# A change to a kernel

A Trainium2 kernel in Tile for eight cores. Each change is traced through the code before it is run; then its result is given, and at the end why.

## The inputs

From the reference program:

~~~python
kernel_name = 'mk_seq_preln_d1_jaxref_r2_cea20f'
~~~

The reference program's inputs, by name, type and shape, before any split over the cores:

~~~text
L0_attn_x: bfloat16 [4, 2048, 512]
L0_attn_ocr_context: bfloat16 [4, 1024, 512]
L0_attn_Wq: bfloat16 [512, 512]
L0_attn_bq: bfloat16 [512]
L0_attn_Wk: bfloat16 [512, 512]
L0_attn_bk: bfloat16 [512]
L0_attn_Wv: bfloat16 [512, 512]
L0_attn_bv: bfloat16 [512]
L0_attn_Wo: bfloat16 [512, 512]
L0_attn_bo: bfloat16 [512]
L0_attn_ocr_bias: bfloat16 [512]
L0_ffn_weight: bfloat16 [512, 512]
L0_ffn_bias: bfloat16 [512]
~~~

## The kernel

This version passes the check below.

~~~python
import math
import ml_dtypes
import numpy as np
import concourse.bass as bass
from concourse import mybir
BF = mybir.dt.bfloat16
F32 = mybir.dt.float32
I32 = mybir.dt.int32
AF = mybir.ActivationFunctionType
ALU = mybir.AluOpType
AX = mybir.AxisListType
PSUM = bass.MemoryType.PSUM
D = 512
SCALE = 1.0 / math.sqrt(32.0)
BAND = 0.1
EPS = 1e-5
def input_shard_spec():
    return {}
def _band_table():
    m = np.ones((128, 132), np.float32)
    for k in range(128):
        m[k, k:k + 5] = math.exp(BAND)
    return m.astype(ml_dtypes.bfloat16)
def _edge_table():
    t = np.ones((8, 128, 4), np.float32)
    e = math.exp(BAND)
    for r in range(8):
        if r % 2 == 0:
            t[r, 0, 0] = t[r, 0, 1] = t[r, 1, 1] = e
        else:
            t[r, 126, 2] = t[r, 127, 2] = t[r, 127, 3] = e
    return t.reshape(1024, 4).astype(ml_dtypes.bfloat16)
def kernel(tc, ins, outs):
    nc = tc.nc
    out = outs[0][:].flatten_outer_dims()
    xf = ins["L0_attn_x"][:].flatten_outer_dims()
    pid = nc.partition_id()
    ident_d = nc.inline_tensor(np.eye(128, dtype=ml_dtypes.bfloat16), name="ident_c")
    band_d = nc.inline_tensor(_band_table(), name="band_c")
    edge_d = nc.inline_tensor(_edge_table(), name="edge_c")
    from contextlib import ExitStack
    with ExitStack() as st:
        cp = st.enter_context(tc.tile_pool(name="const", bufs=1))
        big = st.enter_context(tc.tile_pool(name="big", bufs=1))
        wk = st.enter_context(tc.tile_pool(name="work", bufs=2))
        ep = st.enter_context(tc.tile_pool(name="exp", bufs=3))
        sps = st.enter_context(tc.tile_pool(name="sps", bufs=2, space=PSUM))
        ops = st.enter_context(tc.tile_pool(name="ops", bufs=1, space=PSUM))
        mps = st.enter_context(tc.tile_pool(name="mps", bufs=2, space=PSUM))
        ident = cp.tile([128, 128], BF, name="ident")
        nc.gpsimd.dma_start(out=ident[:], in_=ident_d[:, :])
        other = (pid // 2) * 2048 + (1 - pid % 2) * 1024
        xt = []
        def load_x(t):
            x_t = big.tile([128, D], BF, name=f"x{t}")
            off = pid * 1024 + t * 128 if t < 8 else other + (t - 8) * 128
            nc.sync.dma_start(out=x_t[:], in_=xf[bass.ds(off, 128), :])
            xt.append(x_t)
        wrow = {}
        def load_w(nm, a):
            w = wk.tile([128, D], BF, name="wraw", bufs=12)
            src = ins["L0_ffn_weight" if nm == "f" else f"L0_attn_W{nm}"]
            nc.gpsimd.dma_start(out=w[:], in_=src[a * 128:(a + 1) * 128, :])
            wrow[nm, a] = w
        for nm in "kqv":
            load_w(nm, 0)
        for t in range(16):
            load_x(t)
        def col(nm, key):
            b = cp.tile([128, 4], BF, name=nm)
            nc.gpsimd.dma_start(out=b[:], in_=ins[key][:].rearrange("(g p) -> p g", p=128))
            return b
        def rowb(nm, key):
            b = cp.tile([128, D], BF, name=nm)
            nc.gpsimd.dma_start(out=b[:], in_=ins[key][:].partition_broadcast(128))
            return b
        bq = col("bq", "L0_attn_bq")
        ob = col("ob", "L0_attn_ocr_bias")
        bk = col("bk", "L0_attn_bk")
        bv = rowb("bv", "L0_attn_bv")
        bo = rowb("bo", "L0_attn_bo")
        fb = rowb("fb", "L0_ffn_bias")
        band = cp.tile([128, 132], BF, name="band")
        nc.gpsimd.dma_start(out=band[:], in_=band_d[:, :])
        edge = cp.tile([128, 4], BF, name="edge")
        nc.gpsimd.dma_start(out=edge[:], in_=edge_d[bass.ds(pid * 128, 128), :])
        for nm in "kqvof":
            for a in range(4):
                if (nm, a) not in wrow:
                    load_w(nm, a)
        ones = cp.tile([128, 32], BF, name="ones")
        nc.vector.memset(ones[:], 1.0)
        mhalf = cp.tile([128, 1], F32, name="mhalf")
        nc.vector.memset(mhalf[:], -0.5)
        bqf = cp.tile([128, 4], F32, name="bqf")
        nc.vector.tensor_tensor(bqf[:], bq[:], ob[:], op=ALU.add)
        bkf = cp.tile([128, 4], F32, name="bkf")
        nc.vector.tensor_copy(bkf[:], bk[:])
        WT = {nm: big.tile([128, 4, D], BF, name=f"WT{nm}") for nm in "kqvof"}
        hT = big.tile([128, 4, 2048], BF, name="hT")
        KT = big.tile([128, 4, 2048], BF, name="KT")
        QT = big.tile([128, 4, 1024], BF, name="QT")
        V = big.tile([128, 16, D], BF, name="V")
        OT = big.tile([128, 4, 1024], BF, name="OT")
        def transpose4(src, dst, eng):
            ps = mps.tile([128, 4, 128], BF, name="tps", tag="m")
            for i in range(4):
                nc.tensor.transpose(ps[:, i, :], src[:, i * 128:(i + 1) * 128], ident[:])
            if eng == "a":
                nc.scalar.copy(dst, ps[:])
            else:
                nc.vector.tensor_copy(dst, ps[:])
        def wt_block(nm, a, eng="v", src=None):
            transpose4(wrow[nm, a] if src is None else src, WT[nm][:, :, a * 128:(a + 1) * 128], eng)
        def stats(src, tag):
            s6 = wk.tile([128, 6], F32, name="s6" + tag)
            nc.vector.bn_stats(s6[:], src)
            mv = wk.tile([128, 2], F32, name="mv" + tag)
            nc.vector.bn_aggr(mv[:], s6[:])
            ve = wk.tile([128, 1], F32, name="ve" + tag)
            nc.vector.tensor_scalar(ve[:], mv[:, 1:2], EPS, None, op0=ALU.add)
            rs = wk.tile([128, 1], F32, name="rs" + tag)
            nc.gpsimd.tensor_tensor(rs[:], ve[:], mhalf[:], op=ALU.pow)
            return mv, rs
        def ln_tile(t, eng="v"):
            mv, rs = stats(xt[t][:], "a")
            h = wk.tile([128, D], BF, name="h", bufs=3)
            nc.vector.tensor_scalar(h[:], xt[t][:], mv[:, 0:1], rs[:], op0=ALU.subtract, op1=ALU.mult)
            transpose4(h, hT[:, :, t * 128:(t + 1) * 128], eng)
        def proj_T(nm, g, b, dst, bias):
            ps = mps.tile([128, 512], F32, name="pps", tag="m")
            for i in range(4):
                nc.tensor.matmul(ps[:], WT[nm][:, i, g * 128:(g + 1) * 128], hT[:, i, b * 512:(b + 1) * 512],
                                 start=(i == 0), stop=(i == 3))
            nc.vector.tensor_scalar(dst[:, g, b * 512:(b + 1) * 512], ps[:], bias[:, g:g + 1], None, op0=ALU.add)
        def proj_V(g, b):
            ps = mps.tile([128, 4, 128], F32, name="vps", tag="m")
            for tt in range(4):
                t = b * 4 + tt
                for i in range(4):
                    nc.tensor.matmul(ps[:, tt, :], hT[:, i, t * 128:(t + 1) * 128], WT["v"][:, i, g * 128:(g + 1) * 128],
                                     start=(i == 0), stop=(i == 3))
            nc.vector.tensor_tensor(V[:, b * 4:(b + 1) * 4, g * 128:(g + 1) * 128], ps[:],
                                    bv[:, g * 128:(g + 1) * 128].unsqueeze(1).to_broadcast([128, 4, 128]), op=ALU.add)
        def attn_kt(c, g, kt, O, Dn):
            E = ep.tile([128, 4, 512], BF, name="E")
            for hp in range(2):
                S = sps.tile([128, 2, 512], F32, name="S")
                for j in range(2):
                    hh = hp * 2 + j
                    nc.tensor.matmul(S[:, j, :], KT[32 * hh:32 * hh + 32, g, kt * 128:(kt + 1) * 128],
                                     QT[32 * hh:32 * hh + 32, g, c * 512:(c + 1) * 512], start=True, stop=True)
                nc.scalar.activation(E[:, hp * 2:hp * 2 + 2, :], S[:], AF.Exp, scale=SCALE)
            if kt < 8:
                lo = max(kt * 128 - 2, c * 512)
                hi = min(kt * 128 + 130, c * 512 + 512)
                if lo < hi:
                    o = lo - (kt * 128 - 2)
                    sl = E[:, :, lo - c * 512:hi - c * 512]
                    nc.vector.tensor_tensor(sl, sl, band[:, o:o + hi - lo].unsqueeze(1).to_broadcast([128, 4, hi - lo]),
                                            op=ALU.mult)
            if kt == 8 and c == 1:
                sl = E[:, :, 510:512]
                nc.vector.tensor_tensor(sl, sl, edge[:, 0:2].unsqueeze(1).to_broadcast([128, 4, 2]), op=ALU.mult)
            if kt == 15 and c == 0:
                sl = E[:, :, 0:2]
                nc.vector.tensor_tensor(sl, sl, edge[:, 2:4].unsqueeze(1).to_broadcast([128, 4, 2]), op=ALU.mult)
            for hh in range(4):
                nc.tensor.matmul(O[32 * hh:32 * hh + 32, :], V[:, kt, g * 128 + hh * 32:g * 128 + hh * 32 + 32], E[:, hh, :],
                                 start=(kt == 0), stop=(kt == 15))
            for hh in range(4):
                nc.tensor.matmul(Dn[32 * hh:32 * hh + 32, :], ones[:], E[:, hh, :], start=(kt == 0), stop=(kt == 15))
        def attn_fin(c, g, O, Dn):
            rc = wk.tile([128, 512], F32, name="rc")
            nc.vector.reciprocal(rc[:], Dn[:])
            nc.vector.tensor_tensor(OT[:, g, c * 512:(c + 1) * 512], O[:], rc[:], op=ALU.mult)
        def quant(src, dst, tag):
            s3 = src.rearrange("p (b k) -> p b k", k=32)
            am = wk.tile([128, 16], F32, name="am" + tag)
            nc.vector.tensor_reduce(am[:], s3, axis=AX.X, op=ALU.max, apply_absolute_value=True)
            sc = wk.tile([128, 16], F32, name="sc" + tag)
            nc.vector.tensor_scalar(sc[:], am[:], 1.0 / 7.5, 1e-30, op0=ALU.mult, op1=ALU.max)
            inv = wk.tile([128, 16], F32, name="inv" + tag)
            nc.vector.reciprocal(inv[:], sc[:])
            y = wk.tile([128, 16, 32], F32, name="y" + tag)
            nc.vector.tensor_tensor(y[:], s3, inv[:].unsqueeze(2).to_broadcast([128, 16, 32]), op=ALU.mult)
            m = wk.tile([128, 16, 32], F32, name="m" + tag)
            nc.vector.tensor_scalar(m[:].bitcast(I32), y[:].bitcast(I32), 0x7F800000, None, op0=ALU.bitwise_and)
            nc.vector.tensor_scalar(m[:], m[:], 1.0, 1.5 * 2.0 ** 20, op0=ALU.max, op1=ALU.mult)
            nc.vector.tensor_tensor(y[:], y[:], m[:], op=ALU.add)
            nc.vector.tensor_tensor(y[:], y[:], m[:], op=ALU.subtract)
            nc.vector.tensor_tensor(dst.rearrange("p (b k) -> p b k", k=32), y[:],
                                    sc[:].unsqueeze(2).to_broadcast([128, 16, 32]), op=ALU.mult)
        def ffn_tile(t, ob_t):
            A = mps.tile([128, 512], F32, name="aps", tag="m")
            for g in range(4):
                nc.tensor.matmul(A[:], OT[:, g, t * 128:(t + 1) * 128], WT["o"][:, g, :], start=(g == 0), stop=(g == 3))
            xb = wk.tile([128, D], F32, name="xb")
            nc.gpsimd.tensor_tensor(xb[:], xt[t][:], bo[:], op=ALU.add)
            x1 = wk.tile([128, D], F32, name="x1")
            nc.vector.tensor_tensor(x1[:], A[:], xb[:], op=ALU.add)
            mv, rs = stats(x1[:], "f")
            h2 = wk.tile([128, D], F32, name="h2")
            nc.vector.tensor_scalar(h2[:], x1[:], mv[:, 0:1], rs[:], op0=ALU.subtract, op1=ALU.mult)
            x1b = wk.tile([128, D], F32, name="x1b")
            nc.gpsimd.tensor_tensor(x1b[:], x1[:], fb[:], op=ALU.add)
            xd = wk.tile([128, D], BF, name="xd")
            quant(h2[:], xd[:], "f")
            xdT = wk.tile([128, 4, 128], BF, name="xdT")
            transpose4(xd, xdT[:], "v")
            F = mps.tile([128, 512], F32, name="fps", tag="m")
            for i in range(4):
                nc.tensor.matmul(F[:], xdT[:, i, :], WT["f"][:, i, :], start=(i == 0), stop=(i == 3))
            nc.vector.tensor_tensor(ob_t[:], F[:], x1b[:], op=ALU.add)
        wt_block("k", 0, "a")
        wt_block("q", 0, "a")
        wt_block("v", 0, "a")
        for t in range(4):
            ln_tile(t, "a" if t % 2 else "v")
        gp = st.enter_context(tc.tile_pool(name="gather", bufs=2))
        ov = out.rearrange("(r t p) f -> p r t f", r=8, p=128)
        def send_tile(t):
            mine = gp.tile([128, D], BF, name="mine")
            ffn_tile(t, mine)
            every = gp.tile([128, 8, D], BF, name="every")
            with tc.collective(replica_groups=[list(range(8))], shared_outs=[every[:]], sems=1) as cc:
                (recv,) = cc.sems
                inc = cc.remote_dma_broadcast_einops(every[:], mine[:], remote_sem=recv, repeat="R p f -> S p R f")
                cc.wait_inc(recv, inc, acquire=[every[:]])
            nc.sync.dma_start(out=ov[:, :, t, :], in_=every[:])
        for c in range(2):
            for g in range(4):
                O = ops.tile([128, 512], F32, name="O")
                Dn = ops.tile([128, 512], F32, name="Dn")
                if c == 0:
                    proj_T("q", g, 0, QT, bqf)
                for b in range(4):
                    if c == 0 and g == 0 and b > 0:
                        for t in range(4 * b, 4 * b + 4):
                            ln_tile(t)
                    if c == 0:
                        proj_T("k", g, b, KT, bkf)
                        proj_V(g, b)
                    for kt in range(4 * b, 4 * b + 4):
                        attn_kt(c, g, kt, O, Dn)
                if c == 0:
                    proj_T("q", g, 1, QT, bqf)
                    if g < 3:
                        for nm in "kqv":
                            wt_block(nm, g + 1)
                    wt_block("o", g)
                    wd = wk.tile([128, D], BF, name="wd")
                    quant(wrow["f", g][:], wd[:], "w")
                    wt_block("f", g, src=wd)
                attn_fin(c, g, O, Dn)
            for tt in range(4):
                send_tile(c * 4 + tt)
~~~

## The check

Each version is built for the chip and then run in the instruction-level simulator with its race detector on. The run must end, and the outputs must be finite and agree with the reference within bounds. A version can fail by a data race, a semaphore race, a deadlock, NaN or inf, wrong values, a read of memory that it has not written, or a refusal by the build. The simulator fills memory that was never written with NaN and refuses most reads of bytes that still belong to an earlier tile. Tile gives a tile its slot at its first write; tiles of one tag take their slots in the order in which the code first writes them, while other ready work may be reordered; a deadlock over slots is found when the kernel is built.

## Change 1, to the kernel above

~~~diff
--- before.py
+++ after.py
@@ -1,4 +1,6 @@
 import math
+from collections import deque
+from contextlib import ExitStack
 import ml_dtypes
 import numpy as np
 import concourse.bass as bass
@@ -35,223 +37,393 @@
     out = outs[0][:].flatten_outer_dims()
     xf = ins["L0_attn_x"][:].flatten_outer_dims()
     pid = nc.partition_id()
+    other = (pid // 2) * 2048 + (1 - pid % 2) * 1024
     ident_d = nc.inline_tensor(np.eye(128, dtype=ml_dtypes.bfloat16), name="ident_c")
     band_d = nc.inline_tensor(_band_table(), name="band_c")
     edge_d = nc.inline_tensor(_edge_table(), name="edge_c")
-    from contextlib import ExitStack
+    ENG = mybir.EngineType
     with ExitStack() as st:
         cp = st.enter_context(tc.tile_pool(name="const", bufs=1))
         big = st.enter_context(tc.tile_pool(name="big", bufs=1))
         wk = st.enter_context(tc.tile_pool(name="work", bufs=2))
-        ep = st.enter_context(tc.tile_pool(name="exp", bufs=3))
-        sps = st.enter_context(tc.tile_pool(name="sps", bufs=2, space=PSUM))
+        ep = st.enter_context(tc.tile_pool(name="exp", bufs=4))
+        gp = st.enter_context(tc.tile_pool(name="gather", bufs=2))
+        sps = st.enter_context(tc.tile_pool(name="sps", bufs=3, space=PSUM))
         ops = st.enter_context(tc.tile_pool(name="ops", bufs=1, space=PSUM))
-        mps = st.enter_context(tc.tile_pool(name="mps", bufs=2, space=PSUM))
-        ident = cp.tile([128, 128], BF, name="ident")
-        nc.gpsimd.dma_start(out=ident[:], in_=ident_d[:, :])
-        other = (pid // 2) * 2048 + (1 - pid % 2) * 1024
-        xt = []
+        mps = st.enter_context(tc.tile_pool(name="mps", bufs=1, space=PSUM))
+        xt = {}
         def load_x(t):
             x_t = big.tile([128, D], BF, name=f"x{t}")
             off = pid * 1024 + t * 128 if t < 8 else other + (t - 8) * 128
             nc.sync.dma_start(out=x_t[:], in_=xf[bass.ds(off, 128), :])
-            xt.append(x_t)
+            xt[t] = x_t
         wrow = {}
-        def load_w(nm, a):
-            w = wk.tile([128, D], BF, name="wraw", bufs=12)
+        def load_w(nm, a, eng):
+            w = wk.tile([128, D], BF, name="wraw", bufs=14)
             src = ins["L0_ffn_weight" if nm == "f" else f"L0_attn_W{nm}"]
-            nc.gpsimd.dma_start(out=w[:], in_=src[a * 128:(a + 1) * 128, :])
+            eng.dma_start(out=w[:], in_=src[a * 128:(a + 1) * 128, :])
             wrow[nm, a] = w
+        ident = cp.tile([128, 128], BF, name="ident")
+        nc.scalar.dma_start(out=ident[:], in_=ident_d[:, :])
         for nm in "kqv":
-            load_w(nm, 0)
-        for t in range(16):
+            load_w(nm, 0, nc.scalar)
+        for t in range(8):
             load_x(t)
         def col(nm, key):
             b = cp.tile([128, 4], BF, name=nm)
-            nc.gpsimd.dma_start(out=b[:], in_=ins[key][:].rearrange("(g p) -> p g", p=128))
+            nc.scalar.dma_start(out=b[:], in_=ins[key][:].rearrange("(g p) -> p g", p=128))
             return b
         def rowb(nm, key):
             b = cp.tile([128, D], BF, name=nm)
-            nc.gpsimd.dma_start(out=b[:], in_=ins[key][:].partition_broadcast(128))
+            nc.sync.dma_start(out=b[:], in_=ins[key][:].partition_broadcast(128))
             return b
         bq = col("bq", "L0_attn_bq")
         ob = col("ob", "L0_attn_ocr_bias")
         bk = col("bk", "L0_attn_bk")
         bv = rowb("bv", "L0_attn_bv")
+        band = cp.tile([128, 132], BF, name="band")
+        nc.sync.dma_start(out=band[:], in_=band_d[:, :])
+        edge = cp.tile([128, 4], BF, name="edge")
+        nc.sync.dma_start(out=edge[:], in_=edge_d[bass.ds(pid * 128, 128), :])
+        for t in range(8, 16):
+            load_x(t)
         bo = rowb("bo", "L0_attn_bo")
         fb = rowb("fb", "L0_ffn_bias")
-        band = cp.tile([128, 132], BF, name="band")
-        nc.gpsimd.dma_start(out=band[:], in_=band_d[:, :])
-        edge = cp.tile([128, 4], BF, name="edge")
-        nc.gpsimd.dma_start(out=edge[:], in_=edge_d[bass.ds(pid * 128, 128), :])
-        for nm in "kqvof":
+        for a in range(1, 4):
+            for nm in "kqv":
+                load_w(nm, a, nc.sync)
+        for nm in "of":
             for a in range(4):
-                if (nm, a) not in wrow:
-                    load_w(nm, a)
+                load_w(nm, a, nc.sync)
         ones = cp.tile([128, 32], BF, name="ones")
         nc.vector.memset(ones[:], 1.0)
         mhalf = cp.tile([128, 1], F32, name="mhalf")
         nc.vector.memset(mhalf[:], -0.5)
         bqf = cp.tile([128, 4], F32, name="bqf")
-        nc.vector.tensor_tensor(bqf[:], bq[:], ob[:], op=ALU.add)
         bkf = cp.tile([128, 4], F32, name="bkf")
-        nc.vector.tensor_copy(bkf[:], bk[:])
+        nc.gpsimd.tensor_tensor(bqf[:], bq[:], ob[:], op=ALU.add)
+        nc.gpsimd.tensor_copy(bkf[:], bk[:])
         WT = {nm: big.tile([128, 4, D], BF, name=f"WT{nm}") for nm in "kqvof"}
         hT = big.tile([128, 4, 2048], BF, name="hT")
         KT = big.tile([128, 4, 2048], BF, name="KT")
         QT = big.tile([128, 4, 1024], BF, name="QT")
         V = big.tile([128, 16, D], BF, name="V")
         OT = big.tile([128, 4, 1024], BF, name="OT")
-        def transpose4(src, dst, eng):
-            ps = mps.tile([128, 4, 128], BF, name="tps", tag="m")
+        acc = [big.tile([128, 512], F32, name=f"acc{c}") for c in range(4)]
+        def misc(shape, dt, pro=False):
+            if pro:
+                return sps.tile(shape, dt, name="pm", tag="S")
+            return mps.tile(shape, dt, name="mm", tag="m")
+        def copy(dst, src, eng):
+            (nc.scalar.copy if eng == "a" else nc.vector.tensor_copy)(dst, src)
+        def transpose4(src, dst, eng="v", pro=False):
+            ps = misc([128, 4, 128], BF, pro)
             for i in range(4):
                 nc.tensor.transpose(ps[:, i, :], src[:, i * 128:(i + 1) * 128], ident[:])
-            if eng == "a":
-                nc.scalar.copy(dst, ps[:])
-            else:
-                nc.vector.tensor_copy(dst, ps[:])
-        def wt_block(nm, a, eng="v", src=None):
-            transpose4(wrow[nm, a] if src is None else src, WT[nm][:, :, a * 128:(a + 1) * 128], eng)
-        def stats(src, tag):
-            s6 = wk.tile([128, 6], F32, name="s6" + tag)
+            copy(dst, ps[:], eng)
+        def wt_block(nm, a, eng="v", src=None, pro=False):
+            transpose4(wrow[nm, a] if src is None else src, WT[nm][:, :, a * 128:(a + 1) * 128], eng, pro)
+        def stats(src, tag, bufs=2):
+            s6 = wk.tile([128, 6], F32, name="s6" + tag, bufs=bufs)
             nc.vector.bn_stats(s6[:], src)
-            mv = wk.tile([128, 2], F32, name="mv" + tag)
+            mv = wk.tile([128, 2], F32, name="mv" + tag, bufs=bufs)
             nc.vector.bn_aggr(mv[:], s6[:])
-            ve = wk.tile([128, 1], F32, name="ve" + tag)
-            nc.vector.tensor_scalar(ve[:], mv[:, 1:2], EPS, None, op0=ALU.add)
-            rs = wk.tile([128, 1], F32, name="rs" + tag)
+            ve = wk.tile([128, 1], F32, name="ve" + tag, bufs=bufs)
+            nc.gpsimd.tensor_scalar(ve[:], mv[:, 1:2], EPS, None, op0=ALU.add)
+            rs = wk.tile([128, 1], F32, name="rs" + tag, bufs=bufs)
             nc.gpsimd.tensor_tensor(rs[:], ve[:], mhalf[:], op=ALU.pow)
             return mv, rs
-        def ln_tile(t, eng="v"):
-            mv, rs = stats(xt[t][:], "a")
+        ln = {}
+        def ln_a(t):
+            ln[t] = stats(xt[t][:], "a", bufs=4)
+        def ln_b(t, eng="v", pro=False):
+            mv, rs = ln.pop(t)
             h = wk.tile([128, D], BF, name="h", bufs=3)
             nc.vector.tensor_scalar(h[:], xt[t][:], mv[:, 0:1], rs[:], op0=ALU.subtract, op1=ALU.mult)
-            transpose4(h, hT[:, :, t * 128:(t + 1) * 128], eng)
-        def proj_T(nm, g, b, dst, bias):
-            ps = mps.tile([128, 512], F32, name="pps", tag="m")
-            for i in range(4):
-                nc.tensor.matmul(ps[:], WT[nm][:, i, g * 128:(g + 1) * 128], hT[:, i, b * 512:(b + 1) * 512],
+            transpose4(h, hT[:, :, t * 128:(t + 1) * 128], eng, pro)
+        cur = {}
+        def proj_T(nm, g, lo, n, part, pro=False, eng="v"):
+            dst, bias = (QT, bqf) if nm == "q" else (KT, bkf)
+            if part in (0, None):
+                cur[nm] = misc([128, 512], F32, pro)
+            ps = cur[nm]
+            for i in ((0, 1) if part == 0 else (2, 3) if part == 1 else range(4)):
+                nc.tensor.matmul(ps[:, :n], WT[nm][:, i, g * 128:(g + 1) * 128], hT[:, i, lo:lo + n],
                                  start=(i == 0), stop=(i == 3))
-            nc.vector.tensor_scalar(dst[:, g, b * 512:(b + 1) * 512], ps[:], bias[:, g:g + 1], None, op0=ALU.add)
-        def proj_V(g, b):
-            ps = mps.tile([128, 4, 128], F32, name="vps", tag="m")
-            for tt in range(4):
-                t = b * 4 + tt
+            if part != 0:
+                if eng == "a":
+                    nc.scalar.activation(dst[:, g, lo:lo + n], ps[:, :n], AF.Identity, bias=bias[:, g:g + 1])
+                else:
+                    nc.vector.tensor_scalar(dst[:, g, lo:lo + n], ps[:, :n], bias[:, g:g + 1], None, op0=ALU.add)
+        def proj_V(g, t0, n, part, pro=False):
+            if part in (0, None):
+                cur["v"] = misc([128, 4, 128], F32, pro)
+            ps = cur["v"]
+            rng = range(n) if part is None else range(n // 2) if part == 0 else range(n // 2, n)
+            for tt in rng:
                 for i in range(4):
-                    nc.tensor.matmul(ps[:, tt, :], hT[:, i, t * 128:(t + 1) * 128], WT["v"][:, i, g * 128:(g + 1) * 128],
-                                     start=(i == 0), stop=(i == 3))
-            nc.vector.tensor_tensor(V[:, b * 4:(b + 1) * 4, g * 128:(g + 1) * 128], ps[:],
-                                    bv[:, g * 128:(g + 1) * 128].unsqueeze(1).to_broadcast([128, 4, 128]), op=ALU.add)
-        def attn_kt(c, g, kt, O, Dn):
-            E = ep.tile([128, 4, 512], BF, name="E")
+                    nc.tensor.matmul(ps[:, tt, :], hT[:, i, (t0 + tt) * 128:(t0 + tt + 1) * 128],
+                                     WT["v"][:, i, g * 128:(g + 1) * 128], start=(i == 0), stop=(i == 3))
+            if part != 0:
+                nc.vector.tensor_tensor(V[:, t0:t0 + n, g * 128:(g + 1) * 128], ps[:, :n, :],
+                                        bv[:, g * 128:(g + 1) * 128].unsqueeze(1).to_broadcast([128, n, 128]), op=ALU.add)
+        Es, Ss = {}, {}
+        units = [(c, 0, kp, kp == 0, kp == 3, "A") for c in range(4) for kp in range(4)]
+        units += [(c, 0, kp, kp == 4, kp == 7, "B") for c in range(4) for kp in range(4, 8)]
+        units += [(c, 1, kp, kp == 0, kp == 7, "") for c in range(4) for kp in range(8)]
+        units += [(c, g, kp, kp == 0, kp == 7, "") for c in range(4) for g in (2, 3) for kp in range(8)]
+        NU = len(units)
+        def qk(u):
+            c, g, kp = units[u][:3]
             for hp in range(2):
-                S = sps.tile([128, 2, 512], F32, name="S")
-                for j in range(2):
-                    hh = hp * 2 + j
-                    nc.tensor.matmul(S[:, j, :], KT[32 * hh:32 * hh + 32, g, kt * 128:(kt + 1) * 128],
-                                     QT[32 * hh:32 * hh + 32, g, c * 512:(c + 1) * 512], start=True, stop=True)
-                nc.scalar.activation(E[:, hp * 2:hp * 2 + 2, :], S[:], AF.Exp, scale=SCALE)
-            if kt < 8:
-                lo = max(kt * 128 - 2, c * 512)
-                hi = min(kt * 128 + 130, c * 512 + 512)
-                if lo < hi:
+                S = sps.tile([128, 2, 2, 256], F32, name="S", tag="S")
+                Ss[u, hp] = S
+            for k in range(2):
+                for hh in range(4):
+                    nc.tensor.matmul(Ss[u, hh // 2][:, hh % 2, k, :],
+                                     KT[32 * hh:32 * hh + 32, g, (2 * kp + k) * 128:(2 * kp + k + 1) * 128],
+                                     QT[32 * hh:32 * hh + 32, g, c * 256:(c + 1) * 256], start=True, stop=True)
+        def exps(u):
+            E = ep.tile([128, 4, 2, 256], BF, name="E")
+            Es[u] = E
+            for hp in range(2):
+                nc.scalar.activation(E[:, hp * 2:hp * 2 + 2], Ss.pop((u, hp))[:], AF.Exp, scale=SCALE)
+        def bands(u):
+            c, g, kp = units[u][:3]
+            E = Es[u]
+            for k in range(2):
+                kt = 2 * kp + k
+                lo, hi = max(kt * 128 - 2, c * 256), min(kt * 128 + 130, c * 256 + 256)
+                todo = []
+                if kt < 8 and lo < hi:
                     o = lo - (kt * 128 - 2)
-                    sl = E[:, :, lo - c * 512:hi - c * 512]
-                    nc.vector.tensor_tensor(sl, sl, band[:, o:o + hi - lo].unsqueeze(1).to_broadcast([128, 4, hi - lo]),
-                                            op=ALU.mult)
-            if kt == 8 and c == 1:
-                sl = E[:, :, 510:512]
-                nc.vector.tensor_tensor(sl, sl, edge[:, 0:2].unsqueeze(1).to_broadcast([128, 4, 2]), op=ALU.mult)
-            if kt == 15 and c == 0:
-                sl = E[:, :, 0:2]
-                nc.vector.tensor_tensor(sl, sl, edge[:, 2:4].unsqueeze(1).to_broadcast([128, 4, 2]), op=ALU.mult)
-            for hh in range(4):
-                nc.tensor.matmul(O[32 * hh:32 * hh + 32, :], V[:, kt, g * 128 + hh * 32:g * 128 + hh * 32 + 32], E[:, hh, :],
-                                 start=(kt == 0), stop=(kt == 15))
-            for hh in range(4):
-                nc.tensor.matmul(Dn[32 * hh:32 * hh + 32, :], ones[:], E[:, hh, :], start=(kt == 0), stop=(kt == 15))
-        def attn_fin(c, g, O, Dn):
-            rc = wk.tile([128, 512], F32, name="rc")
-            nc.vector.reciprocal(rc[:], Dn[:])
-            nc.vector.tensor_tensor(OT[:, g, c * 512:(c + 1) * 512], O[:], rc[:], op=ALU.mult)
+                    todo.append((lo - c * 256, hi - c * 256, band[:, o:o + hi - lo]))
+                if kt == 8 and c == 3:
+                    todo.append((254, 256, edge[:, 0:2]))
+                if kt == 15 and c == 0:
+                    todo.append((0, 2, edge[:, 2:4]))
+                for a, b, m in todo:
+                    sl = E[:, :, k, a:b]
+                    nc.vector.tensor_tensor(sl, sl, m.unsqueeze(1).to_broadcast([128, 4, b - a]), op=ALU.mult)
+        def pv(u):
+            c, g, kp, first, last, half = units[u]
+            E = Es.pop(u)
+            if first:
+                cur["o"] = ops.tile([128, 512], F32, name="O")
+            O = cur["o"]
+            for k in range(2):
+                kt = 2 * kp + k
+                for hh in range(4):
+                    nc.tensor.matmul(O[32 * hh:32 * hh + 32, 0:256], V[:, kt, g * 128 + hh * 32:g * 128 + hh * 32 + 32],
+                                     E[:, hh, k, :], start=(first and k == 0), stop=(last and k == 1), skip_group_check=True)
+                for hh in range(4):
+                    nc.tensor.matmul(O[32 * hh:32 * hh + 32, 256:512], ones[:], E[:, hh, k, :],
+                                     start=False, stop=(last and k == 1), skip_group_check=True)
+        dq = deque()
+        def fin(u):
+            c, g, kp, first, last, half = units[u]
+            if not last:
+                return
+            if half == "A":
+                nc.vector.tensor_copy(acc[c][:], cur["o"][:])
+                return
+            if half == "B":
+                od = acc[c]
+                nc.vector.tensor_tensor(od[:], od[:], cur["o"][:], op=ALU.add)
+            else:
+                od = wk.tile([128, 512], F32, name="od")
+                nc.vector.tensor_copy(od[:], cur["o"][:])
+            for q in range(2):
+                dq.append(lambda q=q: nc.vector.reciprocal(od[:, 256 + 128 * q:384 + 128 * q], od[:, 256 + 128 * q:384 + 128 * q]))
+            dq.append(lambda: nc.vector.tensor_tensor(OT[:, g, c * 256:(c + 1) * 256], od[:, 0:256], od[:, 256:512], op=ALU.mult))
         def quant(src, dst, tag):
             s3 = src.rearrange("p (b k) -> p b k", k=32)
             am = wk.tile([128, 16], F32, name="am" + tag)
+            sc = wk.tile([128, 16], F32, name="sc" + tag)
+            inv = wk.tile([128, 16], F32, name="inv" + tag)
+            y = wk.tile([128, 16, 32], F32, name="y" + tag)
+            m = wk.tile([128, 16, 32], F32, name="m" + tag)
             nc.vector.tensor_reduce(am[:], s3, axis=AX.X, op=ALU.max, apply_absolute_value=True)
-            sc = wk.tile([128, 16], F32, name="sc" + tag)
             nc.vector.tensor_scalar(sc[:], am[:], 1.0 / 7.5, 1e-30, op0=ALU.mult, op1=ALU.max)
-            inv = wk.tile([128, 16], F32, name="inv" + tag)
             nc.vector.reciprocal(inv[:], sc[:])
-            y = wk.tile([128, 16, 32], F32, name="y" + tag)
+            yield
             nc.vector.tensor_tensor(y[:], s3, inv[:].unsqueeze(2).to_broadcast([128, 16, 32]), op=ALU.mult)
-            m = wk.tile([128, 16, 32], F32, name="m" + tag)
             nc.vector.tensor_scalar(m[:].bitcast(I32), y[:].bitcast(I32), 0x7F800000, None, op0=ALU.bitwise_and)
+            yield
             nc.vector.tensor_scalar(m[:], m[:], 1.0, 1.5 * 2.0 ** 20, op0=ALU.max, op1=ALU.mult)
             nc.vector.tensor_tensor(y[:], y[:], m[:], op=ALU.add)
+            yield
             nc.vector.tensor_tensor(y[:], y[:], m[:], op=ALU.subtract)
             nc.vector.tensor_tensor(dst.rearrange("p (b k) -> p b k", k=32), y[:],
                                     sc[:].unsqueeze(2).to_broadcast([128, 16, 32]), op=ALU.mult)
-        def ffn_tile(t, ob_t):
-            A = mps.tile([128, 512], F32, name="aps", tag="m")
-            for g in range(4):
-                nc.tensor.matmul(A[:], OT[:, g, t * 128:(t + 1) * 128], WT["o"][:, g, :], start=(g == 0), stop=(g == 3))
-            xb = wk.tile([128, D], F32, name="xb")
-            nc.gpsimd.tensor_tensor(xb[:], xt[t][:], bo[:], op=ALU.add)
-            x1 = wk.tile([128, D], F32, name="x1")
-            nc.vector.tensor_tensor(x1[:], A[:], xb[:], op=ALU.add)
-            mv, rs = stats(x1[:], "f")
-            h2 = wk.tile([128, D], F32, name="h2")
-            nc.vector.tensor_scalar(h2[:], x1[:], mv[:, 0:1], rs[:], op0=ALU.subtract, op1=ALU.mult)
-            x1b = wk.tile([128, D], F32, name="x1b")
-            nc.gpsimd.tensor_tensor(x1b[:], x1[:], fb[:], op=ALU.add)
-            xd = wk.tile([128, D], BF, name="xd")
-            quant(h2[:], xd[:], "f")
-            xdT = wk.tile([128, 4, 128], BF, name="xdT")
-            transpose4(xd, xdT[:], "v")
-            F = mps.tile([128, 512], F32, name="fps", tag="m")
-            for i in range(4):
-                nc.tensor.matmul(F[:], xdT[:, i, :], WT["f"][:, i, :], start=(i == 0), stop=(i == 3))
-            nc.vector.tensor_tensor(ob_t[:], F[:], x1b[:], op=ALU.add)
-        wt_block("k", 0, "a")
-        wt_block("q", 0, "a")
-        wt_block("v", 0, "a")
-        for t in range(4):
-            ln_tile(t, "a" if t % 2 else "v")
-        gp = st.enter_context(tc.tile_pool(name="gather", bufs=2))
+            yield
         ov = out.rearrange("(r t p) f -> p r t f", r=8, p=128)
-        def send_tile(t):
-            mine = gp.tile([128, D], BF, name="mine")
-            ffn_tile(t, mine)
+        def send(t, mine):
             every = gp.tile([128, 8, D], BF, name="every")
             with tc.collective(replica_groups=[list(range(8))], shared_outs=[every[:]], sems=1) as cc:
                 (recv,) = cc.sems
                 inc = cc.remote_dma_broadcast_einops(every[:], mine[:], remote_sem=recv, repeat="R p f -> S p R f")
                 cc.wait_inc(recv, inc, acquire=[every[:]])
             nc.sync.dma_start(out=ov[:, :, t, :], in_=every[:])
-        for c in range(2):
+        def ffn(t, pro=False):
+            xb = wk.tile([128, D], F32, name="xb")
+            nc.gpsimd.tensor_tensor(xb[:], xt[t][:], bo[:], op=ALU.add)
+            A = misc([128, 512], F32, pro)
             for g in range(4):
-                O = ops.tile([128, 512], F32, name="O")
-                Dn = ops.tile([128, 512], F32, name="Dn")
-                if c == 0:
-                    proj_T("q", g, 0, QT, bqf)
+                nc.tensor.matmul(A[:], OT[:, g, t * 128:(t + 1) * 128], WT["o"][:, g, :], start=(g == 0), stop=(g == 3))
+                if g == 1:
+                    yield 526
+            x1 = wk.tile([128, D], F32, name="x1")
+            nc.vector.tensor_tensor(x1[:], A[:], xb[:], op=ALU.add)
+            mv, rs = stats(x1[:], "f")
+            x1b = wk.tile([128, D], F32, name="x1b")
+            nc.gpsimd.tensor_tensor(x1b[:], x1[:], fb[:], op=ALU.add)
+            yield 526
+            h2 = wk.tile([128, D], F32, name="h2")
+            nc.vector.tensor_scalar(h2[:], x1[:], mv[:, 0:1], rs[:], op0=ALU.subtract, op1=ALU.mult)
+            xd = wk.tile([128, D], BF, name="xd")
+            for _ in quant(h2[:], xd[:], "f"):
+                yield 0
+            xdT = wk.tile([128, 4, 128], BF, name="xdT")
+            transpose4(xd, xdT[:], "v", pro)
+            yield 264
+            F = misc([128, 512], F32, pro)
+            for i in range(4):
+                nc.tensor.matmul(F[:], xdT[:, i, :], WT["f"][:, i, :], start=(i == 0), stop=(i == 3))
+                if i == 1:
+                    yield 526
+            mine = gp.tile([128, D], BF, name="mine")
+            nc.vector.tensor_tensor(mine[:], F[:], x1b[:], op=ALU.add)
+            send(t, mine)
+            yield 526
+        def wf_block(a):
+            wd = wk.tile([128, D], BF, name="wd")
+            for _ in quant(wrow["f", a][:], wd[:], "f"):
+                yield 0
+            wt_block("f", a, src=wd)
+            yield 264
+        def chain(*gens):
+            for g_ in gens:
+                yield from g_
+        def one(fn, cost):
+            fn()
+            yield cost
+        def kv_fill(g, b):
+            proj_T("k", g, b * 512, 512, 0)
+            yield 526
+            proj_T("k", g, b * 512, 512, 1)
+            yield 526
+            proj_V(g, b * 4, 4, 0)
+            yield 528
+            proj_V(g, b * 4, 4, 1)
+            yield 528
+        def q_fill(g, b):
+            proj_T("q", g, b * 512, 512, 0)
+            yield 526
+            proj_T("q", g, b * 512, 512, 1)
+            yield 526
+        def w_fill(g):
+            for nm in "kqv":
+                wt_block(nm, g)
+                yield 264
+        def ln_fill(t0):
+            ln_a(t0)
+            yield 0
+            ln_a(t0 + 1)
+            yield 0
+            ln_b(t0)
+            yield 264
+            ln_b(t0 + 1)
+            yield 264
+        with tc.manual_schedule(engines={ENG.PE, ENG.Activation, ENG.DVE}):
+            wt_block("k", 0, "a", pro=True)
+            wt_block("q", 0, "a", pro=True)
+            for t in range(4):
+                ln_a(t)
+            for t in range(2):
+                ln_b(t, "a" if t % 2 else "v", pro=True)
+            wt_block("v", 0, "a", pro=True)
+            proj_T("q", 0, 0, 256, None, pro=True, eng="a")
+            proj_T("k", 0, 0, 256, None, pro=True)
+            qk(0)
+            proj_V(0, 0, 2, None)
+            fill = []
+            def own_rest():
+                for t in range(2, 8, 2):
+                    ln_b(t)
+                    ln_b(t + 1)
+                    if t < 6:
+                        ln_a(t + 2)
+                        ln_a(t + 3)
+                    proj_T("k", 0, t * 128, 256, None)
+                    proj_V(0, t, 2, None)
+                    yield 1000
+                    proj_T("q", 0, t * 128, 256, None)
+                    yield 526
+            fill.append((own_rest(), [0, 1, 1, 2, 2, 11]))
+            for t in range(8, 16, 2):
+                fill.append((ln_fill(t), 14))
+            for b in (2, 3):
+                fill.append((kv_fill(0, b), 15 + 2 * (b - 2)))
+            for g in (1, 2, 3):
+                d = {1: 31, 2: 63, 3: 71}[g]
+                fill.append((w_fill(g), d))
+                fill.append((q_fill(g, 0), d))
                 for b in range(4):
-                    if c == 0 and g == 0 and b > 0:
-                        for t in range(4 * b, 4 * b + 4):
-                            ln_tile(t)
-                    if c == 0:
-                        proj_T("k", g, b, KT, bkf)
-                        proj_V(g, b)
-                    for kt in range(4 * b, 4 * b + 4):
-                        attn_kt(c, g, kt, O, Dn)
-                if c == 0:
-                    proj_T("q", g, 1, QT, bqf)
-                    if g < 3:
-                        for nm in "kqv":
-                            wt_block(nm, g + 1)
-                    wt_block("o", g)
-                    wd = wk.tile([128, D], BF, name="wd")
-                    quant(wrow["f", g][:], wd[:], "w")
-                    wt_block("f", g, src=wd)
-                attn_fin(c, g, O, Dn)
-            for tt in range(4):
-                send_tile(c * 4 + tt)
+                    fill.append((kv_fill(g, b), d + 2 * b))
+                fill.append((q_fill(g, 1), d + 8))
+                if g > 1:
+                    for a in (2 * g - 4, 2 * g - 3):
+                        fill.append((wf_block(a), 80))
+            for a in range(4):
+                fill.append((one(lambda a=a: wt_block("o", a), 264), 79))
+            fq = deque(fill)
+            ready = {83: 0, 99: 1, 115: 2}
+            def run_fill(u):
+                spent = 0
+                while fq:
+                    gen, dl = fq[0]
+                    if isinstance(dl, list):
+                        if not dl:
+                            fq.popleft()
+                            continue
+                        if spent >= 500 and dl[0] > u + 1:
+                            return
+                        spent += max(next(gen), 130)
+                        dl.pop(0)
+                        continue
+                    if spent >= 500 and dl > u + 1:
+                        return
+                    v = next(gen, None)
+                    if v is None:
+                        fq.popleft()
+                        continue
+                    spent += max(v, 260)
+            run_fill(-1)
+            for u in range(NU):
+                exps(u)
+                if u in ready:
+                    c = ready[u] * 2
+                    fq.append((ffn(c), 999))
+                    fq.append((ffn(c + 1), 999))
+                if u + 1 < NU:
+                    qk(u + 1)
+                if u > 0:
+                    pv(u - 1)
+                    fin(u - 1)
+                if dq:
+                    dq.popleft()()
+                bands(u)
+                run_fill(u)
+            pv(NU - 1)
+            fin(NU - 1)
+            while fq:
+                run_fill(999)
+            while dq:
+                dq.popleft()()
+            ga, gb = ffn(6, True), ffn(7, True)
+            alive = [ga, gb]
+            while alive:
+                for g_ in list(alive):
+                    if next(g_, None) is None:
+                        alive.remove(g_)
~~~

### Trace

1. Hunks in order.
 - Pools: `ep` goes to 4 buffers, `sps` to 3 and `mps` to 1; `gp` opens earlier.
 - Loads move from gpsimd to scalar and sync; `wraw` goes to 14 slots.
 - `bqf` and `bkf` move to gpsimd; four `acc` tiles appear.
 - `misc` puts tiles asked for with `pro=True` under tag "S" and others under "m". `stats` takes `bufs`, and `ve` moves to gpsimd. `proj_T` and `proj_V` are cut into parts.
 - Attention becomes 128 units of 256 queries by 256 keys. O and denominator share one bank. `fin`, `dq`, `quant` and `ffn` become deferred work.
 - `manual_schedule` fixes PE, Activation and DVE order. `run_fill` drains `fq` by deadlines; the last two `ffn` generators alternate.

2. PSUM space. An S tile `[128, 2, 2, 256]` F32 is 4 KiB, two banks; three take six. `ops` takes one and `mps` one: eight of eight. `pm` tiles are at most 2 KiB inside an S slot. It fits exactly.

3. SBUF.
 - `big`: 16384 (x) + 20480 (WT) + 16384 (hT) + 16384 (KT) + 8192 (QT) + 16384 (V) + 8192 (OT) + 8192 (acc) = 110592.
 - `work`: 14336 wraw + 3072 h + 4096 od + 16384 (xb, x1, x1b, h2) + 8192 (y, m) + 6144 (xd, xdT, wd), about 52.2 KB plus about 1 KB of small tiles.
 - `exp` 16384, `gather` 18432, `const` about 3.7 KB.
 - The sum is near 202.4 KB, against about 212,800 usable bytes: about 10 KB spare.

4. Can the shared O bank lose a sum? For k=0 of a first unit, `start=(first and k == 0)` on `O[32*hh:..., 0:256]` clears one quadrant of the bank and sets bits only for columns 0:256. The ones matmul then writes 256:512 of that quadrant with `start=False`: bits clear, so it overwrites. The four starts touch four different quadrants, and all precede the denominators. At k=1 both halves accumulate. The Trainium skill states that clearing goes by bank × quadrant and that later groups on disjoint columns may rely on the cleared bits. Sound.

5. Do row tiles collide in `qk`? Head hh writes `Ss[u, hh // 2][:, hh % 2, k, :]`. Index `hh % 2` steps 512 fp32, one bank, so four row tiles use four banks; k=0 and k=1 of one head share a bank with the same row tile. The second `start=True` clears bits, not data, and nothing accumulates there.

6. First trips of `run_fill`. The prologue makes hT tiles 0 and 1, QT 0:256, KT 0:256 and V 0,1; `qk(0)` reads only those.
 - u=-1: first `own_rest` step writes KT 256:512 and V 2,3; spent 1000, next deadline 1 > 0, return.
 - u=0: `qk(1)` needs kp=1, present. The fill writes QT 256:512, then (1 > 1 is false) KT 512:768 and V 4,5.
 - u=1: `qk(2)` is covered; the fill writes QT 512:768, then KT 768:1024 and V 6,7.
 - u=2: `qk(3)` is covered; the fill writes QT 768:1024. Six yields meet six deadlines, so the bare `next(gen)` never raises.

7. Second half of group 0. Four `ln_fill`s run two steps per unit over u=3..10. `kv_fill(0,2)` takes u=11..14, and `qk(16)`, its first reader, is issued at u=15. `kv_fill(0,3)` starts at 15 and is forced to finish at 16 (17 > 17 is false); `qk(18)` is issued at u=17. In time.

8. Group 1: `w_fill` at 17 and 18, q at 18 and 19, kv blocks from 20 at one part per unit. Block 0 ends at 23, before `qk(32)` at u=31. Block 3 ends at 35, before `qk(38)` at u=37. `q_fill(1,1)` ends at 37, before c=2 at unit 48.

9. Head-of-line question: `wf_block(0)` and `(1)`, deadline 80, stand ahead of group 3's deadline 71. Could group 3 start late? Group 2 fills run about u=38..58. Each `wf_block` has five steps of 260 to 264, two per unit, so both end at u=63. `w_fill(3)` falls at 64 and 65, q at 65 and 66, `kv_fill(3,0)` at 67..70. `qk(72)` is issued at u=71, so K and Q exist. Blocks 1 to 3 are then forced by 72, 74 and 76, ahead of `qk(74)`, `qk(76)`, `qk(78)` at 73, 75, 77. The inversion is harmless because unforced pace still gets there. The last `wf` and all `wt_block("o")` are forced by u=79.

10. OT before `ffn`. Group 3 of c=0 ends at unit 79; `fin(79)` runs at u=80 and queues three lambdas, popped at 80, 81, 82. `ready` at 83 reads after that. c=1 finishes at 98 against 99, c=2 at 114 against 115. c=3 is drained by `while dq` before `ffn(6)`. Shortest spacing between finishes that queue work is four units, so `dq` never backs up; `od`, c, g are locals of each `fin` call.

11. Values. `acc[c]` holds both sums of half A and receives half B before the reciprocal. Edge columns 510:512 of the old c=1 become 254:256 of c=3. Band for kt=1 splits into 126:256 with offset 0 and 256:258 with offset 130. Indices agree.

12. Slot cycles. "m" has one slot, yet `fq[0]` runs to its end before another generator starts, so a half-filled `cur["k"]` has no rival. `qk(u+1)` takes the third S slot and then needs `Ss[u,0]`, released by `exps(u)`, issued earlier. O waits for the copy or, for half B, the add in `fin` of the preceding last unit, also earlier. E's fourth predecessor ended in `pv(u-4)`. At the tail two generators hold at most two S slots. LN statistics have four slots, and `ln_b(0)` precedes `ln_a(4)`.

13. Weight slots: f1..f3 wait on the sync queue for k1, q1, v1, freed by `w_fill(1)` at u=17 and 18. Everything before u=17 was loaded earlier in that queue; f1 is read near u=61. No cycle.

14. Operands. `ve` on gpsimd reads SBUF `mv`; `bqf` and `bkf` are SBUF too. The `Identity` activation takes an F32 `[128,1]` bias. DVE `acc + O` has one PSUM input. The plain DMAs on scalar and sync neither cast nor accumulate.

15. Collective inside `manual_schedule`: `mine` and `every` keep two buffers, the acquire and output DMA are as before, and all cores emit the same order. How the builder places collective signals is not in the printed lines.

16. Weighing: no certain fault appears. The riskiest access is the start-less denominator write into O's bank, closed by `start=(first and k == 0)` on the same quadrant just before it. Next is the fill deadline inversion, closed by the count in step 9. The forecast is a pass, with residual doubt over the manual schedule and the collective.

Verdict before the run: it passes the check (chance of passing: 82 in 100).

### Result

The version passed the check.

## Why change 1 passed

A near version read memory that it had not written, or went out of bounds:

~~~text
concourse.bass_interp.WorkerFailure: Worker process crashed during simulation: 1 (exit code 1), 2 (exit code 1), 3 (exit code 1), 4 (exit code 1), 5 (exit code 1), 6 (exit code 1), 7 (exit code 1), 8 (exit code 1)
Worker 1 raised RuntimeError: Attempt to read data for sbuf tensor KT_229 (id: 61) accessed memory that's uninitialized
(The other workers' errors are in this exception's `raised`, and on stderr.)
~~~

From that version to this one:

~~~diff
--- before.py
+++ after.py
@@ -361,5 +361,5 @@
                     proj_T("q", 0, t * 128, 256, None)
                     yield 526
-            fill.append((own_rest(), [1, 3, 2, 7, 3, 11]))
+            fill.append((own_rest(), [0, 1, 1, 2, 2, 11]))
             for t in range(8, 16, 2):
                 fill.append((ln_fill(t), 14))
@@ -379,5 +379,5 @@
                 fill.append((one(lambda a=a: wt_block("o", a), 264), 79))
             fq = deque(fill)
-            ready = {80: 0, 96: 1, 112: 2}
+            ready = {83: 0, 99: 1, 115: 2}
             def run_fill(u):
                 spent = 0
@@ -400,8 +400,7 @@
                         continue
                     spent += max(v, 260)
+            run_fill(-1)
             for u in range(NU):
                 exps(u)
-                if u + 1 < NU:
-                    pass
                 if u in ready:
                     c = ready[u] * 2
~~~

The easiest place to break is the order in which keys are projected. Inside the loop, `qk(u + 1)` comes before `run_fill(u)`, so each slice of `KT` must be written in an earlier trip or before the loop. This rule comes from the code.

The prologue's `proj_T("k", 0, 0, 256, None, pro=True)` writes only columns 0:256. At u=0, `qk(1)` has kp=1 and reads 256:512. The added `run_fill(-1)` runs the first `own_rest` step, which writes those columns. The new list `[0, 1, 1, 2, 2, 11]` then forces 512:768 at u=0 and 768:1024 at u=1, ahead of `qk(2)` and `qk(3)`.

The near version had no `run_fill(-1)`, so its `qk(1)` preceded any fill. The message names uninitialized `KT`; 256:512 is the likely slice. With the call but the old list, u=0 would stop at 2 > 1, and `qk(2)` at u=1 would read 512:768 unwritten (not run).

The near version's `ready = {80: 0, ...}` hid another such fault (not run): `ffn` would read group 3 of `OT` at u=81, while the multiply that writes it pops at u=82. `ready = {83: 0, 99: 1, 115: 2}` closes that.

On a chip. No chip run of this version is shown, and a pass in the simulator leaves that open.

The trace in hindsight. The forecast was right. Step 6 decided it: it ran `run_fill` from u=-1 through u=2 and matched each `KT` slice to its `qk`. Step 10 covered the other repaired place: lambdas pop at 80, 81 and 82 before `ready` at 83. The deadline counts in steps 7 to 9, the space sums and the slot order recount correctly. One sentence of step 13 is too wide: the scalar queue, not the sync queue, loads `ident`, the first three weight blocks and the bias columns; no cycle follows from that. Step 15 rested on left-out lines about how the builder places collective signals; the run settles that doubt for the simulator only. The pass also settles the start-less denominator write and the deadline inversion there.

To carry over. When a change turns inline producers into fills with deadlines, run the first few trips by hand and check that each slice is written before the look-ahead `qk(u + 1)` reads it, including the fill needed before the loop starts.
